# A change to a kernel

A Trainium2 kernel in raw Bass. Each change is traced through the code before it is run; then its result is given, and at the end why.

## The inputs

From the reference program:

~~~python
kernel_name = 'mk_gnn_preln_d2_gnn_r64_0b1a18'
~~~

The reference program's inputs, by name, type and shape:

~~~text
x: float32 [50000, 128]
src: int32 [12500]
dst: int32 [12500]
edge_attr_128: float32 [12500, 128]
edge_weight: float32 [12500]
L0_gnn_W_weight: float32 [128, 128]
L0_gnn_W_bias: float32 [128]
L1_gnn_W: float32 [4, 128, 128]
L1_gnn_We: float32 [4, 128, 128]
L1_gnn_att_src: float32 [4, 128]
L1_gnn_att_dst: float32 [4, 128]
L1_gnn_att_edge: float32 [4, 128]
L1_gnn_bias: float32 [4, 128]
L1_gnn_ln_gamma: float32 [4, 128]
L1_gnn_ln_beta: float32 [4, 128]
~~~

## The kernel

This version passes the check below. Parts that the changes do not touch are left out, as marked.

~~~python
import concourse.bass as bass
from concourse import mybir
from contextlib import ExitStack
F32 = mybir.dt.float32
I32 = mybir.dt.int32
BF16 = mybir.dt.bfloat16
ALU = mybir.AluOpType
ACT = mybir.ActivationFunctionType
AX = mybir.AxisListType
D = 128
N = 50000
E = 12500
L = 4
P = 125
C = E // P
TC = C + 1
W = D + 2
RW = W + 1
Q = 4
# ... lines 20 to 22 left out
XS = 12
# ... lines 24 to 29 left out
def gnn_kernel(nc, x, src, dst, ea, ew, w0, b0, wg, we, att_s, att_d, att_e, bg, gamma, beta, out):
    ctx = ExitStack()
    with ctx:
# ... lines 33 to 35 left out
        def sem(name):
            return ctx.enter_context(nc.semaphore(name))
        class Signal:
            def __init__(self, name):
                self.s, self.base = sem(name), 0
            def at(self, n):
                return self.s, self.base + n
        signals = {}
        def signal(*names):
            for n in names:
                if n not in signals:
                    signals[n] = Signal(n)
            got = [signals[n] for n in names]
            return got if len(got) > 1 else got[0]
        S = sb("S", [P, C, RW])
        T = sb("T", [P, TC, RW])
        RB = sb("R", [D, 11272])
        R = RB[0:P]
# ... lines 54 to 59 left out
        M = R[:, 0:P * C // 2].bitcast(BF16).rearrange("p (c e) -> p c e", c=C)
# ... lines 61 to 66 left out
        XT = sb("XT", [D, NS, Q * P])
        XB = sb("XB", [P, NS, 2, D])
        EDGE = sb("EDGE", [D, C, 2])
        ident = sb("ident", [D, D])
        ones = sb("ones", [D, D])
        ones3 = sb("ones3", [3, D], BF16)
# ... lines 73 to 91 left out
        BR = sb("BR", [3, L + 1, W], BF16)
        BB = sb("BB", [P, L - 1, W])
# ... lines 94 to 102 left out
        DF = sb("DF", [C, P + 2])
# ... lines 104 to 117 left out
        alphaS, aselfS, repNS, DS, WIS, rrS, rrT, scS = (stream(n) for n in (
            "alphaS", "aselfS", "repNS", "DS", "WIS", "rrS", "rrT", "scS"))
# ... lines 120 to 129 left out
        banks = [ctx.enter_context(nc.psum_tensor(f"bank{b}", [D, 512], F32)) for b in range(8)]
        def tiles_of(bank):
            return bank[:, :].rearrange("p (a f) -> p a f", a=Q)
        PT, PZ = banks[0:4], [tiles_of(b) for b in banks[4:8]]
        TURN, CONV, LAYERS, LAST = banks[0], tiles_of(banks[1]), (banks[2], banks[3], banks[6], banks[7]), banks[4:6]
        TURNS = [b[0:KS, 0:P] for b in LAST]
# ... lines 136 to 141 stand in the diff
        out_v = out.rearrange("(i p r) f -> i p r f", p=P, r=Q)
        def dma2(eng, dst_ap, src_ap, s):
            eng.dma_start(dst_ap[0:CORE], src_ap[0:CORE]).then_inc(s, 16)
            eng.dma_start(dst_ap[CORE:P], src_ap[CORE:P]).then_inc(s, 16)
        class Chain:
            def __init__(self, dve, name):
                self.dve, self.done, self.n = dve, signal(name), 0
# ... lines 149 to 153 left out
            def link(self, ins):
                self.add(ins)
                self.wait()
            def end(self):
                self.done.base += self.n
        def take_wait(n):
            nc.vector.memset(taken[:, n:n + 1], 0.0)
        def run_slot(t, count, ops):
            for lag, op in ops:
                if 0 <= t - lag < count:
                    op(t - lag)
# ... lines 165 to 181 left out
        def gather_x(pool, to, idx, c0, c1, done):
            for c in range(c0, c1):
                gather(pool, to[:, c, 0:D], idx[:, c:c + 1], x, N, done)
        s_w = sem("weights_loaded")
# ... lines 186 to 188 left out
        s_bs = sem("bias_split")
        s_br = sem("bias_rows_placed")
# ... lines 191 to 197 left out
        s_e4 = sem("bias_rows_ready")
# ... lines 199 to 205 stand in the diff
        s_wxk = sem("score_weights_kept")
        s_scan = sem("scan_columns_ready")
        s_tr = sem("columns_transposed")
        wide0 = XT[:, :, :].rearrange("p s q -> p (s q)")
# ... lines 210 to 220 left out
        srcF = RB[0:C, 7600:7600 + P]
        VT = RB[0:C, 6700:6700 + D]
        TAB = RB[0:C, 6830:6830 + D]
        DIFF = RB[0:C, 6960:6960 + C]
# ... lines 225 to 235 left out
        GSD = RB[:, 4610:4610 + 2 * L].rearrange("p (l f) -> p l f", l=L)
        KCOL = RB[:, 4620:4620 + L]
        placeI = RB[0:C, 4640:4641].bitcast(I32)
        srcH = RB[0:C, 5300:5300 + P].bitcast(I32)
        hasC = RB[0:C, 5430:5434]
        with nc.Block() as block:
            @block.sync
            def _(sp):
# ... lines 244 to 250 left out
                for a, b in ((WR, wg.rearrange("l k j -> k l j")), (WER, we.rearrange("l k j -> k l j")),
                             (W0R, w0), (GC[:, :], gamma.rearrange("l f -> f l")),
                             (BC[:, :], beta.rearrange("l f -> f l")),
                             (brow[:, 0:L, :], bg.unsqueeze(0)), (brow[:, L, :], b0.unsqueeze(0)),
# ... lines 255 to 261 stand in the diff
                sp.wait_ge(s_e4, 1)
                sp.wait_ge(s_ebz, 1)
                for a in range(Q):
                    for j in range(3):
# ... lines 266 to 273 stand in the diff
            def _(act):
                for n, att in enumerate((att_s, att_d, att_e)):
                    if n:
                        act.wait_ge(s_attf, n)
                    act.dma_start(attb[:, :], att.rearrange("l f -> (l f)").unsqueeze(0)
                                  .broadcast_to([D, L * D])).then_inc(s_att, 16)
                act.wait_ge(s_att, 48)
            @block.gpsimd
            def _(pool):
                z1 = sem("zeros_set")
                nc.gpsimd.memset(ident[:, :], 0.0).then_inc(z1, 1)
                nc.gpsimd.memset(ones[:, :], 1.0)
                nc.gpsimd.memset(ones3[:, :], 1.0)
# ... lines 287 to 290 left out
                nc.gpsimd.affine_select(out=ident[:, :], in_=ident[:, :], compare_op=ALU.not_equal,
                                        fill=1.0, base=0, pattern=[[-1, D]], channel_multiplier=1)
                nc.gpsimd.affine_select(out=MF[:, :], in_=MF[:, :], compare_op=ALU.is_gt, fill=0.0,
                                        base=0, pattern=[[1, C]], channel_multiplier=-1)
                nc.gpsimd.affine_select(out=MB[:, :], in_=MB[:, :], compare_op=ALU.is_gt, fill=0.0,
                                        base=0, pattern=[[-1, C]], channel_multiplier=1)
# ... lines 297 to 303 left out
                nc.gpsimd.iota(placeI, pattern=[[1, 1]], base=0, channel_multiplier=1).then_inc(s_id, 1)
            @block.tensor
            def _(pe):
# ... lines 307 to 309 left out
                pe.wait_ge(s_scan, 1)
                turn(PT[3], srcF)
                nc.tensor.transpose(PT[3][0:P, C:2 * C], DF[:, 1:P + 1], ident[0:C, 0:C]).then_inc(s_tr, 1)
                pe.wait_ge(s_scan, 2)
                nc.tensor.transpose(banks[4][0:P, 0:C], repN[:, :], ident[0:C, 0:C]).then_inc(s_tr, 1)
                pe.wait_ge(s_w, 144)
                nc.tensor.transpose(PT[0][:, 0:D], W0R, ident[:, :]).then_inc(s_wT, 1)
# ... lines 317 to 331 left out
                nc.tensor.transpose(PT[2][:, 0:D], WC[:, 0, :], ident[:, :]).then_inc(s_made, 1)
# ... lines 333 to 353 left out
                nc.tensor.matmul(PT[3][:, 16:26], ones[:, :], GP, start=True, stop=True).then_inc(s_made, 1)
                for n in range(2):
                    pe.wait_ge(s_diag, n + 1)
                    nc.tensor.matmul(PZ[n][0:C, 0, 0:C], ones[0:C, 0:C], DG[:, :],
                                     start=True, stop=True).then_inc(s_bc, 1)
            @block.vector
            def _(dve):
# ... lines 361 to 376 left out
                take.then_inc(s_scan, 1)
# ... lines 378 to 387 left out
                nc.vector.tensor_tensor(repN[:, :], rep[:, :], repC[:, :], ALU.subtract).then_inc(s_scan, 1)
# ... lines 389 to 407 left out
                dve.wait_ge(s_w, 144)
# ... lines 409 to 442 left out
                for l in range(L):
                    dve.wait_ge(s_made, l + 1)
                    nc.vector.tensor_copy(XE[:, l, D + l:D + l + 1], CCOL[:, l:l + 1])
                    nc.vector.tensor_copy(XE[:, l, 0:D + l], PT[2 + l % 2][:, 0:D + l]).then_inc(s_kept, 1)
# ... lines 447 to 460 left out
                nc.vector.tensor_copy(E4, PT[3][0:L, 128:128 + D]).then_inc(s_e4, 1)
# ... lines 462 to 475 left out
                nc.vector.tensor_scalar(DG[:, :], ident[0:C, 0:C], DF[:, 1:2], None, ALU.mult).then_inc(s_diag, 1)
                dve.wait_ge(s_bc, 1)
                ch.link(nc.vector.scalar_tensor_tensor(MF[:, :], PZ[0][0:C, 0, 0:C], DF[:, P:P + 1], MF[:, :],
                                                       ALU.is_equal, ALU.mult))
                nc.vector.tensor_scalar(DG[:, :], ident[0:C, 0:C], DF[:, P:P + 1], None, ALU.mult).then_inc(s_diag, 1)
                dve.wait_ge(s_bc, 2)
# ... lines 482 to 518 left out
        def carries(pe, seg, steps):
            for n, (kind, o) in steps:
                pe.wait_ge(*seg.asked.at(n + 1))
                if kind == "total":
                    ins = nc.tensor.matmul(CARRY[0:C, 0:1], MF[:, :], o[:, P - 1:P], start=True, stop=True)
                elif kind == "spread":
# ... lines 525 to 532 left out
        s_eaT = sem("edge_attr_transposed")
        s_eac = sem("edge_attr_transposed_copied")
# ... lines 535 to 546 stand in the diff
        s_sgn = sem("less_counted")
        s_le = sem("up_to_compared")
# ... lines 549 to 551 left out
        SELS = YB[0:P, 0:2, :, :]
        CMP = YB[0:P, 2, :, :].rearrange("p a f -> p (a f)").bitcast(BF16)[:, 0:2 * Q * P] \
# ... lines 554 to 559 stand in the diff
            @block.gpsimd
            def _(pool):
                gather_x(pool, S, srcI, 0, C, s_xsrc)
            @block.vector
            def _(dve):
# ... lines 565 to 570 left out
                ch.add(nc.vector.tensor_scalar(VT[:, 0:P], DF[:, 1:P + 1], 1.0, None, ALU.add))
# ... lines 572 to 576 left out
                ch.add(nc.vector.reciprocal(isq[:, :], ls[:, :]))
                ch.link(nc.vector.reciprocal(mx[:, :], lg[:, :]))
# ... lines 579 to 595 stand in the diff
                        dve.wait_ge(s_cnt, g - 1)
                    nc.vector.tensor_tensor(CMP[:, g % 2, :, :], SELS[:, g % 2, :, 0:P],
                                            S1[:, g * Q:(g + 1) * Q].unsqueeze(2).broadcast_to([P, Q, P]),
                                            ALU.is_le).then_inc(s_le, 1)
                    nc.vector.tensor_copy(SEL3[:, g * Q:(g + 1) * Q, :], SELS[:, g % 2, :, P:P + 3])
# ... lines 601 to 621 stand in the diff
                ch.link(nc.vector.tensor_tensor(DEG, NLE, NLT, ALU.subtract))
                ch.add(nc.vector.tensor_scalar(HIT, DEG, 0.5, None, ALU.is_ge))
# ... lines 624 to 638 left out
                ch.link(nc.vector.tensor_scalar(NLE, NLE, float(NOWHERE), None, ALU.add))
                ch.link(nc.vector.tensor_copy(rowI[:, :], NLE))
# ... lines 641 to 646 stand in the diff
                                                    None, ALU.add))
                for l in range(L):
                    seg.total(lg[:, :], AE[:, l, :])
                    ch.link(nc.vector.tensor_tensor(AL[:, l, :], lg[:, :], mx[:, :], ALU.mult))
            @block.tensor
# ... lines 652 to 673 stand in the diff
                        pe.wait_ge(s_tab, 2)
                    if g >= 2:
                        pe.wait_ge(s_selc, g - 1)
                    for a in range(Q):
# ... lines 678 to 716 stand in the diff
                ins.then_inc(s_aet, 1)
                carries(pe, seg, [(2 + l, ("total", lg[:, :])) for l in range(L)])
            @block.scalar
# ... lines 720 to 752 stand in the diff
                "counted1", "variance1", "root1", "inverse1", "scale1", "rows1_vector", "rows1_scalar", "turned1",
# ... lines 754 to 756 left out
            (layers_done, normed, first_sum, s1_ready, mixed1, mixed2, second_sum, s2_ready, mixed3, mixed4, third_sum,
             s3_ready, mixed5, s_turned, s_copied, last_done, last_squared, last_sum, last_root, last_inverse, multiplied,
             out_ready) = signal(
# ... lines 760 to 762 left out
            def rows(g):
                return X[:, g % XS * Q:(g % XS + 1) * Q, :]
# ... lines 765 to 775 left out
            with nc.Block() as block:
# ... lines 777 to 786 left out
                def _(sp):
                    for g in range(min(XS, groups)):
                        dma2(sp, rows(g), x_v[first_group + g], loaded[g % XS].s)
                    for g in range(groups):
                        sp.wait_ge(*out_ready.at(g + 1))
                        dma2(sp, out_v[first_group + g], rows(g), stored[g % XS].s)
                        if g and g - 1 + XS < groups:
                            sp.wait_ge(*stored[(g - 1) % XS].at(32 * ((g - 1) // XS + 1)))
                            dma2(sp, rows(g - 1), x_v[first_group + g - 1 + XS], loaded[(g - 1) % XS].s)
                    for g in range(max(groups - XS, 0), groups):
                        sp.wait_ge(*stored[g % XS].at(32 * (g // XS + 1)))
                @block.tensor
                def _(pe):
# ... lines 800 to 818 left out
                    def last_layer(g):
                        pe.wait_ge(*s_copied.at(g + 1))
                        for a in range(Q):
                            nc.tensor.matmul(last_of(g)[:, a, :], h0(g, a), AC[3], start=a == 0, stop=False,
                                             skip_group_check=True)
                    def add_biases(g):
                        nc.tensor.matmul(LAST[g % 2][0:P, :], SB[:, g % 2, :], EB[:, :], start=False,
                                         stop=True, skip_group_check=True).then_inc(last_done.s, 1)
                    def turn_s(g):
# ... lines 828 to 830 left out
                        nc.tensor.transpose(TURNS[g % 2], SV[:, g % NS, :],
                                            ident[0:P, 0:P]).then_inc(s_turned.s, 1)
# ... lines 833 to 845 left out
                def _(act):
# ... lines 847 to 875 left out
                    def copy2(g):
# ... lines 877 to 879 left out
                        nc.scalar.activation(XT[:, g % NS, :], TURN[:, 0:Q * P], ACT.Relu).then_inc(copied2.s, 1)
# ... lines 881 to 925 left out
                def _(dve):
# ... lines 927 to 937 left out
                    def statistics1(g):
                        dve.wait_ge(*loaded[g % XS].at(32 * (g // XS + 1)))
# ... lines 940 to 1063 left out
            for sig in (counted1, var1, rooted1, inverted1, scaled1, y1_vector, y1_scalar, turned1, copied1, conv_done,
# ... lines 1065 to 1068 left out
                sig.base += groups
            mixed4.base += 2 * groups
            for sig in (layers_done, normed):
                sig.base += groups * Q
            for s in range(XS):
                loaded[s].base += 32 * ((groups - s + XS - 1) // XS)
                stored[s].base += 32 * ((groups - s + XS - 1) // XS)
# ... lines 1076 to 1082 stand in the diff
        STORES = NU // STORE
        def conv_layer():
            (counted1, var1, rooted1, inverted1, scaled1, rows1, masked, diag_ready, gathered, copied1, conv_done,
             sloped, leaked, edged, added, beta_added, counted2, var2, rooted2, inverted2, scaled2, rows2, turned2,
             copied2, score_done, score_kept) = signal(
# ... lines 1088 to 1091 left out
            x_stage, x_act, x_pe = signal("crossing_vector", "crossing_scalar", "crossing_tensor")
            x1_kept = [signal(f"x1_kept_{k}") for k in range(NS)]
            slots = range(NU + 8)
            def two(buf, n):
                return buf[:, 2 * n:2 * n + 2, 0:D]
# ... lines 1097 to 1103 stand in the diff
                        if n % STORE == STORE - 1:
                            sp.wait_ge(*score_kept.at(n + 1))
                            dma2(sp, row_v[:, 2 * (n + 1 - STORE):2 * n + 2, :], T[:, 2 * (n + 1 - STORE):2 * n + 2, :], s_rows)
# ... lines 1107 to 1115 left out
                def _(pool):
                    def diagonal(n):
                        if n >= NS:
                            pool.wait_ge(*gathered.at(n - NS + 1))
                        nc.gpsimd.tensor_tensor(DGB[:, n % NS, :, :], ident[0:P, 0:P].unsqueeze(1).broadcast_to([P, 2, P]),
                                                repNS[:, 2 * n:2 * n + 2].unsqueeze(2).broadcast_to([P, 2, P]),
# ... lines 1122 to 1140 left out
                def _(pe):
                    def aggregate(n):
# ... lines 1143 to 1150 left out
                        for a in range(2):
                            o = PT[r][:, (2 + a) * P:(3 + a) * P]
                            nc.tensor.matmul(o, Y[:, r, a, :], MA[:, r, a, :], start=True, stop=False,
                                             skip_group_check=True)
                            ins = nc.tensor.matmul(o, Y[:, r, 2 + a, :], DGB[:, r, a, :], start=False, stop=True,
                                                   skip_group_check=True)
                        ins.then_inc(gathered.s, 1)
                    def conv(n):
# ... lines 1159 to 1161 left out
                        products(PZ[n % NS], XT[:, n % NS, :], W0[:, :], L).then_inc(conv_done.s, 1)
# ... lines 1163 to 1177 left out
                    nc.tensor.transpose(banks[0][0:C, 0:D], EDGE[:, :, 1], ident[:, :]).then_inc(x_pe.s, 1)
# ... lines 1179 to 1181 left out
                    nc.tensor.matmul(banks[1][:, 0:C], YX[:, :], ident[0:C, 0:C], start=False, stop=True).then_inc(x_pe.s, 1)
# ... lines 1183 to 1186 left out
                    nc.tensor.transpose(banks[3][:, 0:C], T[0:C, C, 0:D], ident[0:C, 0:C]).then_inc(x_pe.s, 1)
# ... lines 1188 to 1190 left out
                def _(act):
# ... lines 1192 to 1207 left out
                    def copy1(n):
# ... lines 1209 to 1211 left out
                        nc.scalar.activation(XT[:, n % NS, :], PT[n % NS][:, 0:Q * P], ACT.Copy).then_inc(copied1.s, 1)
                    def slope(n):
                        act.wait_ge(*conv_done.at(n + 1))
                        nc.scalar.mul(Y[:, n % NS, :, :], PZ[n % NS][0:P, :, :], 0.01).then_inc(sloped.s, 1)
# ... lines 1216 to 1238 left out
                def _(dve):
# ... lines 1240 to 1263 left out
                    def scale(o, m, r, ready, done):
                        def op(n):
                            dve.wait_ge(*ready.at(n + 1))
                            nc.vector.scalar_tensor_tensor(o[:, n % NS, :], m[:, n % NS, :, 0], -1.0, r[:, n % NS, :],
# ... lines 1268 to 1275 stand in the diff
                                                alphaS[:, 2 * n:2 * n + 2].unsqueeze(2).broadcast_to([P, 2, P]),
                                                ALU.mult).then_inc(masked.s, 1)
                    def edge(n):
                        dve.wait_ge(*copied1.at(n + 1))
                        nc.vector.tensor_copy(EDGE[:, 2 * n:2 * n + 2, :],
                                              XT[:, n % NS, 2 * P:4 * P].rearrange("p (a e) -> p a e", a=2)[:, :, 0:P:P - 1]
                                              ).then_inc(edged.s, 1)
                    def leak(n):
                        dve.wait_ge(*sloped.at(n + 1))
                        nc.vector.tensor_tensor(Y[:, n % NS, :, :], Y[:, n % NS, :, :], PZ[n % NS][0:P, :, :],
                                                ALU.max).then_inc(leaked.s, 1)
                    def copy2(n):
# ... lines 1288 to 1290 left out
                        nc.vector.tensor_copy(XT[:, n % NS, :], PT[n % NS][:, 0:Q * P]).then_inc(copied2.s, 1)
                    def keep_scores(n):
                        dve.wait_ge(*score_done.at(n + 1))
                        nc.vector.tensor_copy(S[:, 2 * n:2 * n + 2, D:W], PZ[n % NS][0:P, 0:2, 0:2])
                        nc.vector.tensor_copy(T[:, 2 * n:2 * n + 2, D:W], PZ[n % NS][0:P, 2:4, 0:2]).then_inc(score_kept.s, 1)
# ... lines 1296 to 1316 left out
                    xs2 = signal("crossing_counted")
# ... lines 1318 to 1328 left out
                    stage(nc.vector.tensor_copy(T[0:C, C, D:W], banks[4][0:C, 0:2]), 12)
                    xs2.base += 3
            for sig in (counted1, var1, rooted1, inverted1, scaled1, rows1, masked, diag_ready, gathered, copied1,
                        conv_done, sloped, leaked, edged, added, beta_added, counted2, var2, rooted2, inverted2, scaled2,
                        rows2, turned2, copied2, score_done, score_kept):
                sig.base += NU
# ... lines 1335 to 1340 stand in the diff
            for c in range(a, b):
# ... lines 1342 to 1345 left out
        def attention(l):
            final = l == L - 1
            act_in, act_out, columns_in, weights_out, weights_in = signal(
                "exponents_ready", "exp_done", "score_columns_turned", "weights_ready", "weights_turned")
            rooted, scored = signal("root1", "scale1")
            segbox = []
            score_x = T[0:C, C, D:W] if l == 0 else sx[:, 3:5]
            with nc.Block() as block:
# ... lines 1354 to 1412 left out
                def _(pe):
# ... lines 1414 to 1418 left out
                    nc.tensor.transpose(banks[2][0:C, 0:P], target, ident[0:P, 0:P])
                    if l:
                        pe.wait_ge(*scored.at(2))
                    nc.tensor.transpose(banks[0][0:C, 0:P], source, ident[0:P, 0:P]).then_inc(columns_in.s, 1)
# ... lines 1423 to 1426 left out
                    nc.tensor.transpose(banks[0][0:P, 0:C], alpha[:, :], ident[0:C, 0:C])
                    nc.tensor.transpose(banks[0][0:P, C:2 * C], tmp[:, :], ident[0:C, 0:C]).then_inc(weights_in.s, 1)
                @block.scalar
                def _(act):
                    if l:
                        nc.scalar.activation(rrT[:, :], T[:, 0:C, W], ACT.Sqrt, bias=epsc[:, 0:1])
                        nc.scalar.activation(sx[:, 0:1], T[0:C, C, W:RW], ACT.Sqrt,
                                             bias=epsc[0:C, 0:1]).then_inc(rooted.s, 1)
                        nc.scalar.activation(rrS[:, :], S[:, :, W], ACT.Sqrt, bias=epsc[:, 0:1]).then_inc(rooted.s, 1)
                    act.wait_ge(*act_in.at(1))
                    nc.scalar.activation(alpha[:, :], lg[:, :], ACT.Exp).then_inc(act_out.s, 1)
# ... lines 1438 to 1445 stand in the diff
            for s in (columns_in, weights_out, weights_in):
                s.base += 1
            for s in (rooted, scored):
                s.base += 2 if l else 0
            bias_t, bias_s = signal("addend_added", "score_kept")
            (masked, diag_ready, gathered, agg_copied, edged, agg_done, turned, turned_copied, next_done, squared,
             rooted, inverted, t_ready, scaled, x_stage, x_act, x_pe) = signal(
# ... lines 1453 to 1456 left out
            cols = D if final else W
            def product(bank, at, parts=P):
                return bank[0:parts, at:at + 2 * W].rearrange("p (a f) -> p a f", a=2)[:, :, 0:cols]
            with nc.Block() as block:
                @block.sync
                def _(sp):
# ... lines 1463 to 1472 left out
                    else:
                        for i in range(STORES):
                            c0, c1 = 2 * i * STORE, 2 * (i + 1) * STORE
# ... lines 1476 to 1494 left out
                def _(pe):
                    def aggregate(n):
# ... lines 1497 to 1501 left out
                        for a in range(2):
                            o = banks[r][:, a * P:(a + 1) * P]
                            nc.tensor.matmul(o, S[:, 2 * n + a, 0:D], MA[:, r, a, :], start=True, stop=False,
                                             skip_group_check=True)
                            ins = nc.tensor.matmul(o, T[:, 2 * n + a, 0:D], DGB[:, r, a, :], start=False, stop=True,
                                                   skip_group_check=True)
# ... lines 1508 to 1532 left out
                    nc.tensor.transpose(banks[0][0:C, 0:D], EDGE[:, :, 1], ident[:, :]).then_inc(x_pe.s, 1)
# ... lines 1534 to 1541 left out
                def _(act):
# ... lines 1543 to 1549 left out
                    def copy_t(n):
# ... lines 1551 to 1555 left out
                        nc.scalar.activation(XT[:, r, 0:2 * P], banks[r][:, 0:2 * P], ACT.Copy).then_inc(agg_copied.s, 1)
                    def squares(n):
# ... lines 1558 to 1571 left out
                        for a in range(2):
                            nc.scalar.activation(Y[:, r, 2 + a, :], S[:, 2 * n + a, 0:D], ACT.Square, scale=D ** -0.5,
                                                 accum_out=S[:, 2 * n + a, W:RW])
# ... lines 1575 to 1579 left out
                    for t in slots:
                        run_slot(t, NU, [(3, root), (1, copy_t), (2, squares)] if final else [(4, squares), (2, copy_t), (0, diagonal)])
                    if not final:
                        act.wait_ge(*x_stage.at(3))
                        nc.scalar.activation(YX[:, :], T[0:C, C, 0:D], ACT.Square, scale=D ** -0.5,
                                             accum_out=T[0:C, C, W:RW]).then_inc(x_act.s, 1)
# ... lines 1586 to 1590 left out
                    nc.scalar.activation(sx[:, 1:2], sx[:, 0:1], ACT.Sqrt, bias=epsc[0:C, 0:1]).then_inc(x_act.s, 1)
                @block.vector
# ... lines 1593 to 1598 stand in the diff
                                                alphaS[:, 2 * n:2 * n + 2].unsqueeze(2).broadcast_to([P, 2, P]),
                                                ALU.mult).then_inc(masked.s, 1)
                    def diagonal(n):
                        if n >= NS:
                            dve.wait_ge(*gathered.at(n - NS + 1))
                        nc.vector.tensor_tensor(DGB[:, n % NS, :, :], ident[0:P, 0:P].unsqueeze(1).broadcast_to([P, 2, P]),
                                                aselfS[:, 2 * n:2 * n + 2].unsqueeze(2).broadcast_to([P, 2, P]),
                                                ALU.mult).then_inc(diag_ready.s, 1)
                    def edge(n):
                        dve.wait_ge(*agg_copied.at(n + 1))
                        nc.vector.tensor_copy(EDGE[:, 2 * n:2 * n + 2, :],
                                              XT[:, n % NS, 0:2 * P].rearrange("p (a e) -> p a e", a=2)[:, :, 0:P:P - 1]
                                              ).then_inc(edged.s, 1)
                    def copy_s(n):
# ... lines 1613 to 1616 left out
                        nc.vector.tensor_copy(XT[:, r, 2 * P:4 * P], banks[4 + r][:, 0:2 * P]).then_inc(turned_copied.s, 1)
                    def add_bias_t(n):
                        dve.wait_ge(*agg_done.at(n + 1))
                        nc.vector.tensor_tensor(T[:, 2 * n:2 * n + 2, 0:W], product(banks[n % NS], 2 * P),
                                                BB[:, l:l + 1, :].broadcast_to([P, 2, W]), ALU.add).then_inc(bias_t.s, 1)
# ... lines 1622 to 1659 left out
                    if not final:
                        dve.wait_ge(*x_pe.at(3))
                        stage(nc.vector.tensor_copy(T[0:C, C, 0:W], banks[2][0:C, 0:W]), 3)
# ... lines 1663 to 1669 left out
                    nc.vector.tensor_tensor(T[0:C, C, 0:D], SLX[:, :], END[:, :], ALU.add).then_inc(x_stage.s, 1)
            for sig in (masked, diag_ready, gathered, agg_copied, edged, agg_done, t_ready):
# ... lines 1672 to 1677 stand in the diff
            x_pe.base += 3
# ... lines 1679 to 1701 left out
~~~

## The check

Each version is built for the chip and then run in the instruction-level simulator with its race detector on. The run must end, and the outputs must be finite and agree with the reference within bounds. A version can fail by a data race, a semaphore race, a deadlock, NaN or inf, wrong values, a read of memory that it has not written, or a refusal by the build. The simulator fills memory that was never written with NaN and refuses most reads of bytes that still belong to an earlier tile. The race detector takes semaphore waits and drains, with what follows from them, as order. Queue order serves between TensorE's matmuls and transposes, except in the row-tile case below; on another engine it does not order a compute instruction's write after an earlier compute instruction's read, whatever the distance. It also counts as data races, when nothing orders them, two engines on one PSUM bank and 32-partition quadrant, reads included; two matmuls from different row tiles of one tiling mode into one bank and quadrant; and two Pool instructions in which different Q7 cores both read or both write the same 16 partitions, the cores being counted from each operand's start partition. A wait on an engine's compute instruction covers its earlier compute instructions. Most reads of SBUF or PSUM bytes last written under another tensor's name are refused, padding included.

## Change 1, to the kernel above

~~~diff
--- before.py
+++ after.py
@@ -136,6 +136,9 @@
         row_t = nc.dram_tensor("row_t", [P * TC, RW], F32, kind="Internal").ap()
         x1_t = nc.dram_tensor("x1_t", [P * TC, D], F32, kind="Internal").ap()
         m_t = nc.dram_tensor("m_t", [P, C * P], BF16, kind="Internal").ap()
+        src_t = nc.dram_tensor("src_t", [C, P], F32, kind="Internal").ap()
+        dst_t = nc.dram_tensor("dst_t", [C, P], F32, kind="Internal").ap()
+        m_v = m_t.rearrange("p (c e) -> p c e", c=C)
         row_v = row_t.rearrange("(p c) f -> p c f", p=P)
         x1_v = x1_t.rearrange("(p c) f -> p c f", p=P)
         x_v = x.rearrange("(i p r) f -> i p r f", p=P, r=Q)
@@ -199,7 +202,9 @@
         s_eb = sem("bias_blocks_placed")
         s_ebz = sem("bias_blocks_cleared")
         s_bc = sem("row_broadcast")
-        s_ea = sem("edge_attr_loaded")
+        ring = [signal(f"ring_loaded_{n}") for n in range(XS)]
+        src_rows, dst_rows, ea_rows = ring[0:3], ring[3:7], ring[7:12]
+        s_ids = signal("ring_stored_0")
         s_xsrc = sem("x_src_gathered")
         s_xdst = sem("x_dst_gathered")
         s_wx = sem("score_weights_ready")
@@ -255,7 +260,14 @@
                              (G3[:, :], gamma[L - 1:L, :].broadcast_to([P, D])),
                              (B3[:, :], beta[L - 1:L, :].broadcast_to([P, D]))):
                     sp.dma_start(a, b).then_inc(s_w, 16)
-                dma2(sp, T[:, 0:C, 0:D], ea.rearrange("(c p) f -> p c f", p=P), s_ea)
+                sp.wait_ge(s_scan, 1)
+                sp.dma_start(src_t, srcF).then_inc(s_ids.s, 16)
+                sp.dma_start(dst_t, DF[:, 1:P + 1]).then_inc(s_ids.s, 16)
+                sp.wait_ge(s_w, 144)
+                ea_v = ea.rearrange("(c p) f -> p c f", p=P)
+                for k in range(5):
+                    c0, c1 = k * C // 5, (k + 1) * C // 5
+                    dma2(sp, T[:, c0:c1, 0:D], ea_v[:, c0:c1, :], ea_rows[k].s)
                 sp.wait_ge(s_bs, 1)
                 for k in range(3):
                     sp.dma_start(BR[k:k + 1, :, :], bpart[:, k, :, :]).then_inc(s_br, 16)
@@ -266,8 +278,7 @@
                         sp.dma_start(EB[j * Q + a:j * Q + a + 1, a * D:(a + 1) * D],
                                      E4[j + 1:j + 2, :]).then_inc(s_eb, 16)
                     sp.dma_start(EB[KS - 1:KS, a * D:(a + 1) * D], E4[0:1, :]).then_inc(s_eb, 16)
-                sp.wait_ge(s_eb, 16 * 4 * Q)
-                sp.wait_ge(s_br, 48)
+                sp.wait_ge(*s_ids.at(32))
             s_att = sem("att_loaded")
             s_attf = sem("att_used")
             @block.scalar
@@ -535,12 +546,10 @@
         s_aep = sem("edge_term_ready")
         s_aes = sem("edge_term_stored")
         s_aet = sem("edge_term_transposed")
-        s_rowb = sem("targets_broadcast")
         s_mask = sem("masks_made")
         s_mst = sem("masks_stored")
         s_vt = sem("table_ready")
         s_tab = sem("table_differenced")
-        s_src = sem("sources_broadcast")
         s_ge = sem("tiles_compared")
         s_sel = sem("tiles_selected")
         s_selc = sem("tiles_copied")
@@ -554,6 +563,9 @@
             .rearrange("p (s a e) -> p s a e", s=2, a=Q)
         SJ = YB[0:P, 3, :, :]
         EG = C // Q
+        SRCB = [RB[0:C, c0:c0 + Q * P] for c0 in (8400, 8900, 9400)]
+        TGTB = [R[:, c0:c0 + Q * P] for c0 in (9900, 10400)] + [
+            XB[:, :, :, :].rearrange("p s a f -> p (s a f)")[:, c0:c0 + Q * P] for c0 in (0, 500)]
         AES = R[:, 6300:6300 + C * L].rearrange("p (c l) -> p c l", l=L)
         with nc.Block() as block:
             segbox = []
@@ -579,17 +591,23 @@
                 nc.vector.tensor_tensor(alpha[:, :], isq[:, :], wE[:, :], ALU.mult).then_inc(s_cols, 1)
                 dve.wait_ge(s_turned, 1)
                 ch.add(nc.vector.tensor_copy(WIS[:, :], banks[6][0:P, 0:C]))
-                dve.wait_ge(s_bc, 3)
-                ch.link(nc.vector.tensor_copy(BB[:, :, :], banks[5][0:P, 0:(L - 1) * W]
-                                              .rearrange("p (l f) -> p l f", l=L - 1)))
                 dve.wait_ge(s_tab, 1)
                 nc.vector.tensor_copy(TAB, banks[4][0:C, 0:D]).then_inc(s_tab, 1)
                 def compare_tiles(g):
-                    dve.wait_ge(s_src, g + 1)
+                    dve.wait_ge(*src_rows[g % 3].at(16 * (g // 3 + 1)))
                     if g >= 2:
                         dve.wait_ge(s_sel, g - 1)
-                    nc.vector.tensor_scalar(XT[0:C, 2 + g % 2, :], PT[g % 2][0:C, 0:Q * P], DF[:, 1:2], None,
+                    nc.vector.tensor_scalar(XT[0:C, 2 + g % 2, :], SRCB[g % 3], DF[:, 1:2], None,
                                             ALU.is_ge).then_inc(s_ge, 1)
+                def mask(g):
+                    dve.wait_ge(*dst_rows[g % 4].at(32 * (g // 4 + 1)))
+                    nc.vector.tensor_tensor(M[:, g * Q:(g + 1) * Q, :], TGTB[g % 4].rearrange("p (a e) -> p a e", a=Q),
+                                            DS[:, g * Q:(g + 1) * Q].unsqueeze(2).broadcast_to([P, Q, P]),
+                                            ALU.is_equal).then_inc(s_mask, 1)
+                def keep_edge_term(g):
+                    dve.wait_ge(s_aep, g + 1)
+                    nc.vector.tensor_copy(AES[:, g * Q:(g + 1) * Q, :],
+                                          PT[2 + g % 2][0:P, 0:Q * L].rearrange("p (a l) -> p a l", a=Q)).then_inc(s_aes, 1)
                 def count(g):
                     dve.wait_ge(s_selc, g + 1)
                     if g >= 2:
@@ -601,21 +619,8 @@
                     dve.wait_ge(s_le, g + 1)
                     nc.vector.tensor_reduce(NLE[:, g * Q:(g + 1) * Q], CMP[:, g % 2, :, :], AX.X,
                                             ALU.add).then_inc(s_cnt, 1)
-                for g in range(EG + 2):
-                    if g < EG:
-                        compare_tiles(g)
-                    if g >= 2:
-                        count(g - 2)
-                for g in range(EG):
-                    dve.wait_ge(s_rowb, g + 1)
-                    nc.vector.tensor_tensor(M[:, g * Q:(g + 1) * Q, :],
-                                            PT[2 + g % 2][0:P, 0:Q * P].rearrange("p (a e) -> p a e", a=Q),
-                                            DS[:, g * Q:(g + 1) * Q].unsqueeze(2).broadcast_to([P, Q, P]),
-                                            ALU.is_equal).then_inc(s_mask, 1)
-                for g in range(EG):
-                    dve.wait_ge(s_aep, g + 1)
-                    nc.vector.tensor_copy(AES[:, g * Q:(g + 1) * Q, :],
-                                          PZ[g % 2][0:P, 0, 0:Q * L].rearrange("p (a l) -> p a l", a=Q)).then_inc(s_aes, 1)
+                for t in range(EG + 3):
+                    run_slot(t, EG, [(0, compare_tiles), (2, count), (3, keep_edge_term), (0, mask)])
                 dve.wait_ge(s_sgn, EG)
                 dve.wait_ge(s_cnt, EG)
                 ch.link(nc.vector.tensor_scalar(NLT, SGN, -0.5, 0.5 * P, ALU.mult, ALU.add))
@@ -641,6 +646,9 @@
                 dve.wait_ge(s_sroot, 1)
                 ch.link(nc.vector.reciprocal(HIT, ROOT))
                 ch.link(nc.vector.tensor_tensor(alphaS[:, :], WIS[:, :], HIT, ALU.mult))
+                dve.wait_ge(s_bc, 3)
+                ch.link(nc.vector.tensor_copy(BB[:, :, :], banks[5][0:P, 0:(L - 1) * W]
+                                              .rearrange("p (l f) -> p l f", l=L - 1)))
                 dve.wait_ge(s_aet, 1)
                 for l in range(L):
                     ch.link(nc.vector.tensor_scalar(AE[:, l, :], banks[6][0:C, l * P:(l + 1) * P], KL[:, l:l + 1],
@@ -652,22 +660,11 @@
             def _(pe):
                 seg = segbox[0]
                 carries(pe, seg, [(0, ("total", run[:, :])), (1, ("spread", lg[:, :]))])
-                nc.tensor.matmul(banks[5][0:P, 0:(L - 1) * W].rearrange("p (l f) -> p l f", l=L - 1), ones3[:, 0:P],
-                                 BR[:, 0:L - 1, :], start=True, stop=True).then_inc(s_bc, 1)
                 pe.wait_ge(s_vt, 1)
                 pe.wait_ge(s_degm, 1)
                 nc.tensor.matmul(banks[4][0:C, 0:D], DIFF, VT, start=True, stop=True).then_inc(s_tab, 1)
                 pe.wait_ge(s_cols, 1)
                 nc.tensor.transpose(banks[6][0:P, 0:C], alpha[:, :], ident[0:C, 0:C]).then_inc(s_turned, 1)
-                def broadcast_sources(g):
-                    if g >= 2:
-                        pe.wait_ge(s_ge, g - 1)
-                    for a in range(Q):
-                        c = g * Q + a
-                        ins = nc.tensor.matmul(PT[g % 2][0:C, a * P:(a + 1) * P],
-                                               ident[0:C, c:c + 1].broadcast_to([C, C]), srcF, start=True, stop=True,
-                                               skip_group_check=True)
-                    ins.then_inc(s_src, 1)
                 def select_tiles(g):
                     pe.wait_ge(s_ge, g + 1)
                     if g == 0:
@@ -678,39 +675,27 @@
                         ins = nc.tensor.matmul(PZ[g % 2][0:P, a, :], XT[0:C, 2 + g % 2, a * P:(a + 1) * P], TAB,
                                                start=True, stop=True, skip_group_check=True)
                     ins.then_inc(s_sel, 1)
-                for g in range(EG + 1):
-                    if g < EG:
-                        broadcast_sources(g)
-                    if g:
-                        select_tiles(g - 1)
-                for g in range(EG):
-                    if g >= 2:
-                        pe.wait_ge(s_mask, g - 1)
-                    for a in range(Q):
-                        c = g * Q + a
-                        ins = nc.tensor.matmul(PT[2 + g % 2][0:P, a * P:(a + 1) * P],
-                                               ident[0:C, c:c + 1].broadcast_to([C, P]), DF[:, 1:P + 1],
-                                               start=True, stop=True, skip_group_check=True)
-                    ins.then_inc(s_rowb, 1)
-                pe.wait_ge(s_ea, 32)
                 def transpose(g):
+                    if g % (EG // 5) == 0:
+                        pe.wait_ge(*ea_rows[g // (EG // 5)].at(32))
                     if g >= 2:
                         pe.wait_ge(s_eac, g - 1)
                     transposes(PT[g % 2], [T[:, g * Q + a, 0:D] for a in range(Q)]).then_inc(s_eaT, 1)
-                pe.wait_ge(s_ge, EG)
-                pe.wait_ge(s_selc, EG)
-                transpose(0)
-                for g in range(EG):
-                    if g + 1 < EG:
-                        transpose(g + 1)
+                def edge_term(g):
                     pe.wait_ge(s_eac, g + 1)
                     if g >= 2:
                         pe.wait_ge(s_aes, g - 1)
                     for a in range(Q):
-                        ins = nc.tensor.matmul(PZ[g % 2][0:P, 0, a * L:(a + 1) * L],
+                        ins = nc.tensor.matmul(PT[2 + g % 2][0:P, a * L:(a + 1) * L],
                                                XT[:, g % 2, a * P:(a + 1) * P], VE[:, :], start=True, stop=True,
                                                skip_group_check=True)
                     ins.then_inc(s_aep, 1)
+                for t in range(EG + 2):
+                    run_slot(t, EG, [(0, transpose), (1, select_tiles), (1, edge_term)])
+                pe.wait_ge(s_br, 48)
+                pe.wait_ge(s_selc, EG)
+                nc.tensor.matmul(banks[5][0:P, 0:(L - 1) * W].rearrange("p (l f) -> p l f", l=L - 1), ones3[:, 0:P],
+                                 BR[:, 0:L - 1, :], start=True, stop=True).then_inc(s_bc, 1)
                 pe.wait_ge(s_aes, EG)
                 for l in range(L):
                     ins = nc.tensor.transpose(banks[6][0:C, l * P:(l + 1) * P], AES[:, :, l], ident[0:P, 0:P])
@@ -720,33 +705,57 @@
             def _(act):
                 act.wait_ge(s_degm, 1)
                 nc.scalar.activation(ls[:, :], lg[:, :], ACT.Sqrt).then_inc(s_degr, 1)
-                for g in range(EG):
+                def copy_tiles(g):
                     act.wait_ge(s_sel, g + 1)
                     if g >= 2:
                         act.wait_ge(s_cnt, g - 1)
                     nc.scalar.activation(SELS[:, g % 2, :, :], PZ[g % 2][0:P, :, :], ACT.Copy).then_inc(s_selc, 1)
+                def count_less(g):
                     act.wait_ge(s_selc, g + 1)
                     for a in range(Q):
                         ins = nc.scalar.activation(SJ[:, a, 0:P], SELS[:, g % 2, a, 0:P], ACT.Sign,
                                                    bias=NEG[:, g * Q + a:g * Q + a + 1],
                                                    accum_out=SGN[:, g * Q + a:g * Q + a + 1])
                     ins.then_inc(s_sgn, 1)
-                for g in range(EG):
+                def copy_turned(g):
                     act.wait_ge(s_eaT, g + 1)
                     if g >= 2:
                         act.wait_ge(s_aep, g - 1)
                     nc.scalar.activation(XT[:, g % 2, :], PT[g % 2][:, 0:Q * P], ACT.Copy).then_inc(s_eac, 1)
+                for t in range(EG + 1):
+                    run_slot(t, EG, [(0, copy_turned), (1, copy_tiles), (1, count_less)])
                 act.wait_ge(s_sdeg, 1)
                 nc.scalar.activation(ROOT, DEG, ACT.Sqrt).then_inc(s_sroot, 1)
             @block.sync
             def _(sp):
-                sp.wait_ge(s_mask, EG)
-                dma2(sp, m_t, R[:, 0:P * C // 2].bitcast(BF16), s_mst)
-                sp.wait_ge(s_mst, 32)
+                src_v = src_t.rearrange("t e -> (t e)")
+                dst_v = dst_t.rearrange("t e -> (t e)")
+                for g in range(EG):
+                    if g >= 3:
+                        sp.wait_ge(s_ge, g - 2)
+                    sp.dma_start(SRCB[g % 3], src_v[g * Q * P:(g + 1) * Q * P].unsqueeze(0)
+                                 .broadcast_to([C, Q * P])).then_inc(src_rows[g % 3].s, 16)
+                    if g >= 4:
+                        sp.wait_ge(s_mask, g - 3)
+                    dma2(sp, TGTB[g % 4], dst_v[g * Q * P:(g + 1) * Q * P].unsqueeze(0).broadcast_to([P, Q * P]),
+                         dst_rows[g % 4].s)
+                for k in range(5):
+                    sp.wait_ge(s_mask, (k + 1) * EG // 5)
+                    c0, c1 = k * C // 5, (k + 1) * C // 5
+                    dma2(sp, m_v[:, c0:c1, :], M[:, c0:c1, :], s_mst)
+                sp.wait_ge(s_eb, 16 * 4 * Q)
+                sp.wait_ge(s_br, 48)
+                sp.wait_ge(s_mst, 160)
         segbox[0].end()
+        s_ids.base += 32
+        for g in range(EG):
+            src_rows[g % 3].base += 16
+            dst_rows[g % 4].base += 32
+        for k in ea_rows:
+            k.base += 32
         def dense(first_group, groups, moves, move, arrive):
-            loaded = [signal(f"x_loaded_{s}") for s in range(XS)]
-            stored = [signal(f"out_stored_{s}") for s in range(XS)]
+            loaded = [signal(f"ring_loaded_{s}") for s in range(XS)]
+            stored = [signal(f"ring_stored_{s}") for s in range(XS)]
             (counted1, var1, rooted1, inverted1, scaled1, y1_vector, y1_scalar, turned1, copied1, conv_done, sloped,
              leaked, joined, counted2, var2, rooted2, inverted2, scaled2, y2_vector, y2_scalar, turned2, copied2,
              beta_added) = signal(
@@ -1076,7 +1085,17 @@
         def first_moves(pool, a, b):
             gather_x(pool, T, dstI, a, b, s_xdst)
         dense(0, SHARES[0], TC, first_moves, [(s_xsrc, 16 * C), (s_xdst, 16 * TC)])
-        s_ml = sem("masks_loaded")
+        MC = C // 5
+        masks_loaded = [signal(f"ring_loaded_{s}") for s in range(5)]
+        def load_masks(sp):
+            for k in range(5):
+                dma2(sp, M[:, k * MC:(k + 1) * MC, :], m_v[:, k * MC:(k + 1) * MC, :], masks_loaded[k].s)
+        def wait_masks(dve, n):
+            if 2 * n % MC == 0:
+                dve.wait_ge(*masks_loaded[2 * n // MC].at(32))
+        def masks_used():
+            for s in masks_loaded:
+                s.base += 32
         s_x1 = sem("x1_stored")
         s_rows = sem("rows_stored")
         STORE = 5
@@ -1097,7 +1116,7 @@
             with nc.Block() as block:
                 @block.sync
                 def _(sp):
-                    dma2(sp, R[:, 0:P * C // 2].bitcast(BF16), m_t, s_ml)
+                    load_masks(sp)
                     for n in range(NU):
                         sp.wait_ge(*beta_added.at(n + 1))
                         dma2(sp, x1_v[:, 2 * n:2 * n + 2, :], XB[:, n % NS, :, :], x1_kept[n % NS].s)
@@ -1268,8 +1287,7 @@
                                                            ALU.mult, ALU.mult).then_inc(done.s, 1)
                         return op
                     def mask(n):
-                        if n == 0:
-                            dve.wait_ge(s_ml, 32)
+                        wait_masks(dve, n)
                         if n >= NS:
                             dve.wait_ge(*gathered.at(n - NS + 1))
                         nc.vector.tensor_tensor(MA[:, n % NS, :, :], M[:, 2 * n:2 * n + 2, :],
@@ -1335,6 +1353,7 @@
             x_stage.base += 12
             x_act.base += 5
             x_pe.base += 5
+            masks_used()
         conv_layer()
         s_refresh = sem("s_refreshed")
         def refresh(pool, a, b):
@@ -1438,8 +1457,7 @@
                     nc.scalar.activation(aself[:, :], ls[:, :], ACT.Exp).then_inc(act_out.s, 1)
                 @block.sync
                 def _(sp):
-                    dma2(sp, R[:, 0:P * C // 2].bitcast(BF16), m_t, s_ml)
-                    sp.wait_ge(s_ml, 32 * (l + 2))
+                    load_masks(sp)
             segbox[0].end()
             act_in.base += 1
             act_out.base += 2
@@ -1593,6 +1611,7 @@
                 def _(dve):
                     def mask(n):
                         r = n % NS
+                        wait_masks(dve, n)
                         if n >= NS:
                             dve.wait_ge(*gathered.at(n - NS + 1))
                         nc.vector.tensor_tensor(MA[:, r, :, :], M[:, 2 * n:2 * n + 2, :],
@@ -1672,6 +1691,7 @@
                 sig.base += NU
             for sig in (squared, rooted, inverted) if final else (turned, turned_copied, next_done, bias_t, bias_s):
                 sig.base += NU
+            masks_used()
             scaled.base += NU + 1 if final else 0
             x_stage.base += 4 if final else 3
             x_act.base += 2 if final else 1
~~~

### Trace

1. The hunks in order.
   - DRAM `src_t`, `dst_t` [100,125] F32 and the view `m_v`.
   - `ring` of 12 `Signal`s replaces `s_ea`; `s_ids` is `ring_stored_0`.
   - Setup sync: stores of `srcF` and `DF[:, 1:P + 1]`; `ea` goes into T in five parts; the `s_eb` and `s_br` waits move out.
   - `SRCB` (RB words 8400 to 9899) and `TGTB` (R 9900 to 10899, XB 0 to 999).
   - DVE: the BB copy moves; compare, count, edge term and mask are interleaved.
   - PE: both broadcasts removed; edge terms move to banks 2 and 3; the `BR` matmul moves behind the tile loop.
   - ACT: one merged loop.
   - Sync: row loads, then `m_v` stores in five parts.
   - `loaded`/`stored` renamed; mask reloads in five parts with `wait_masks`.

2. Are the staged rows complete when stored? The store follows `sp.wait_ge(s_scan, 1)`. TensorE reads the same `srcF` and `DF[:, 1:P + 1]` after that same wait, and later printed lines only read them. `sp.wait_ge(*s_ids.at(32))` ends setup, both increments being needed, so `src_t` and `dst_t` have landed before the second block reads them. The base then rises by 32. The nine `s_w` transfers give 144 and are issued before the new waits, so the printed lines show no cycle in setup.

3. Are the rows the same values as the removed broadcasts? The flat slice `src_v[g*500:(g+1)*500]` is tiles 4g to 4g+3, which `ident[0:C, c:c + 1]` formerly selected. For g=0 it is tiles 0 to 3, for g=12 tiles 48 to 51, for g=24 tiles 96 to 99, ending at 12500 exactly. `SRCB` ends at 9900 where `TGTB` starts, and M ends at word 6250, so these views do not overlap each other. XB's 500 to 1000 needs at least 1000 words; slot index `2 + g % 2` shows NS of at least 4, so XB has 1024.

4. Is a slot overwritten early, or a semaphore filled by two loads? Source slot 0: g=3 is issued after `s_ge` reaches 1, so compare(0) has finished and had waited for 16. compare(3) waits 32; compare(24) waits 16*9=144, and nine loads use that slot. Target slot 0: g=4 follows `s_mask` 1; mask(4) waits 64, mask(24) waits 224, and seven loads of 32 give 224. Only one generation is in flight per semaphore, which the Trainium skill's page on DMA asks for. The base loop adds 16 and 32 per g, agreeing.

5. Does the new interleaving lock up? At t=0 DVE runs compare(0) and mask(0); PE runs transpose(0); ACT runs copy_turned(0). PE t=1: transpose(1), select(0) needs `s_ge` 1 and `s_tab` 2, both given before DVE leaves t=0; edge_term(0) needs `s_eac` 1. ACT t=1: copy_turned(1), copy_tiles(0), count_less(0). DVE t=2: count(0) needs `s_selc` 1; t=3: keep_edge_term(0) needs `s_aep` 1. Middle: edge_term(12) at PE t=13 needs `s_aes` 11, given by keep_edge_term(10) at DVE t=13. That slot first needs `s_sel` 12 from PE t=12, `s_selc` 12 from ACT t=12 and `s_aep` 11 from PE t=11. Each is earlier. Sync at g=13 needs `s_ge` 11 and `s_mask` 10, also earlier. Last: PE ends at t=26, DVE at t=27 with keep_edge_term(24), ACT at t=25. No cycle.

6. Are the shared banks free? transpose(g) writes bank g%2 after `s_eac` g-1, so the ACT read of g-2 is done. select(g) keeps its release through `s_selc`, edge_term(g) uses banks 2 and 3 after `s_aes` g-1. Bank 4 is reread for TAB before `s_tab` 2. The `BR` matmul writes bank 5 after `s_selc` 25, so the last ACT read is over, and after `s_br` 48. BB waits `s_bc` 3, the third increment. Bank 6's WIS copy precedes keep_edge_term(24) on DVE, which `s_aes` 25 covers.

7. Does XT or SELS lose an ordering on one engine? copy_turned(g) overwrites XT slot g%2 after `s_aep` g-1, so edge_term(g-2) has read it; compare(g) waits `s_sel` g-1. For SELS, copy_tiles(g) overwrites what count_less(g-2) read on the same engine, where queue order is not enough. The ACT wait `s_selc` g, met before count_less(g-1), is on copy_tiles(g-1), which follows count_less(g-2) in the queue and so covers it. The merged order keeps this.

8. Did the removed BB `link` guard anything? It waited for earlier `ch.add`s. `ch.link` of `mx` has covered those before it; only WIS follows, first read at `alphaS` after many later links.

9. Are the masks stored and reloaded whole? Part k waits `s_mask` 5(k+1), covering columns 20k to 20k+19. Five pairs give 160, the `s_mst` wait. On reload MC=20: `wait_masks` fires at n=0, 10, 20, 30, 40 for parts 0 to 4, each before its first column; n=9 reads columns 18 and 19. Conv and both attention layouts call it, and `masks_used` adds 32 only after the consumer block. No `dense` call is printed between load and use, so the shared bases hold.

10. Does moving `s_eb` and `s_br` expose the sources? The `E4` and `bpart` reads may still be in flight in the second block, which now writes M, XT and XB early. If `E4` or `bpart` lies under those bytes, that is a data race. Their definitions are left out, so nothing printed shows an overlap. EB's consumers follow the sync wait at the block's end, and `BR`'s consumer waits for itself.

11. Are T and operand rules satisfied? transpose(0), (5) and (20) wait for parts 0, 1 and 4, matching columns 0, 20 and 80. The compare and mask inputs are SBUF views starting at partition 0 in the printed definitions; DMA touches no PSUM.

12. Forecast: counts, slots and banks close. The riskiest new access is the refill of `SRCB`/`TGTB`, closed by `sp.wait_ge(s_ge, g - 2)` and `sp.wait_ge(s_mask, g - 3)`. The residue is a race on the unprinted homes of `E4` and `bpart`. A pass is expected.

Verdict before the run: it passes the check (chance of passing: 71 in 100).

### Result

The version passed the check. It also gave the right result on a Trainium2 chip.

## Why change 1 passed

A near version failed with a data race:

~~~text
RaceCondition: Single-core race (core 0)
READ(BR) without proper synchronization with prior op WRITE(BR) that updates bias_rows_placed to 16, but this READ only waited on bias_rows_placed >= 0. The prior op is SDMA packets on HWDGE queue of SP (qSPDynamicHW) engines 0,1,2,3,4,5,6,7,8,9,10,11,12 (#26 on engine 0).
Prior Instruction I-82 :  SP DMACopy wait:S[bias_split]>=1 out=[dt.bfloat16@BR_set:[[650, 1], [50, 13], [1, 50]]] in=[dt.bfloat16@R_set+5440:[[22544, 1], [50, 13], [1, 50]]] queue=qSPDynamicHW mode=Copy oob_is_err=True cce_op=AluOpType.bypass single_packet=False ant_dge_precooked=False  update:S[bias_rows_placed]+=16
[cut]
~~~

From that version to this one:

~~~diff
--- before.py
+++ after.py
@@ -592,7 +592,4 @@
                 dve.wait_ge(s_turned, 1)
                 ch.add(nc.vector.tensor_copy(WIS[:, :], banks[6][0:P, 0:C]))
-                dve.wait_ge(s_bc, 3)
-                ch.link(nc.vector.tensor_copy(BB[:, :, :], banks[5][0:P, 0:(L - 1) * W]
-                                              .rearrange("p (l f) -> p l f", l=L - 1)))
                 dve.wait_ge(s_tab, 1)
                 nc.vector.tensor_copy(TAB, banks[4][0:C, 0:D]).then_inc(s_tab, 1)
@@ -650,4 +647,7 @@
                 ch.link(nc.vector.reciprocal(HIT, ROOT))
                 ch.link(nc.vector.tensor_tensor(alphaS[:, :], WIS[:, :], HIT, ALU.mult))
+                dve.wait_ge(s_bc, 3)
+                ch.link(nc.vector.tensor_copy(BB[:, :, :], banks[5][0:P, 0:(L - 1) * W]
+                                              .rearrange("p (l f) -> p l f", l=L - 1)))
                 dve.wait_ge(s_aet, 1)
                 for l in range(L):
@@ -661,6 +661,4 @@
                 seg = segbox[0]
                 carries(pe, seg, [(0, ("total", run[:, :])), (1, ("spread", lg[:, :]))])
-                nc.tensor.matmul(banks[5][0:P, 0:(L - 1) * W].rearrange("p (l f) -> p l f", l=L - 1), ones3[:, 0:P],
-                                 BR[:, 0:L - 1, :], start=True, stop=True).then_inc(s_bc, 1)
                 pe.wait_ge(s_vt, 1)
                 pe.wait_ge(s_degm, 1)
@@ -695,4 +693,8 @@
                 for t in range(EG + 2):
                     run_slot(t, EG, [(0, transpose), (1, select_tiles), (1, edge_term)])
+                pe.wait_ge(s_br, 48)
+                pe.wait_ge(s_selc, EG)
+                nc.tensor.matmul(banks[5][0:P, 0:(L - 1) * W].rearrange("p (l f) -> p l f", l=L - 1), ones3[:, 0:P],
+                                 BR[:, 0:L - 1, :], start=True, stop=True).then_inc(s_bc, 1)
                 pe.wait_ge(s_aes, EG)
                 for l in range(L):
~~~

The change takes `sp.wait_ge(s_br, 48)` off the end of the setup sync program and issues it only late in the second block. The three DMAs that write `BR` can therefore still be running when that block's TensorE program starts. The place most easily broken is the `BR` matmul.

The near version issues that matmul right after the first `carries`, with no wait on `s_br`. Its message reports READ(BR) against I-82, an SP copy that raises `bias_rows_placed` to 16, while the read waited only for >= 0. The reader's id is cut; the only read of `BR` in the lines that differ is the `BR` matmul. In the kernel before the change the old wait at the end of setup protected it.

This version puts `pe.wait_ge(s_br, 48)` directly before the matmul: three rows at 16 each make 48, so all have landed. The rule comes from the Trainium skill's DMA page (data has landed once the full completion increment has arrived) and the message shows the race detector applying it. Issuing late also puts the matmul behind the tiles in bank 5, which `pe.wait_ge(s_selc, EG)` closes: all 25 tile copies, 12 of them from bank 5, are done before the bank is rewritten.

The trace in hindsight. The forecast was right. Step 6's "after `s_br` 48", repeated in step 10, decided it, though step 12 ranked the `SRCB`/`TGTB` refill as riskier.

Step 10 is false in "If `E4` or `bpart` lies under those bytes, that is a data race". The message puts the source at R_set+5440, word 1360 if bytes or 2720 if bf16 elements; both lie below M's 6250, yet no race was reported. Likely order: the mask waits for a later load on the SP queue, and the DMA page says an earlier descriptor on the same engine queue has then finished reading.

Step 10 rested on left-out definitions. The passing run settles its doubt for the checker; the `E4` location remains unprinted.

To carry over. When a wait for DMA completion moves from the end of one block to a later point, find every reader of the destination that the old wait covered, and check that each now waits for the full count itself or is ordered after a wait for it, as `EB`'s consumers follow the sync wait at the block's end.
